# A change to a kernel

A Trainium2 kernel in Tile. Each change is traced through the code before it is run; then its result is given, and at the end why.

## The inputs

The reference program's inputs, by name, type and shape:

~~~text
L0_attn_x: float32 [16, 256, 128]
L0_attn_W_qkv: float32 [128, 384]
L0_attn_ln_gamma: float32 [8]
L0_attn_ln_beta: float32 [8]
L0_attn_W_proj: float32 [128, 128]
L0_attn_b_proj: float32 [128]
L0_ffn_Wqkv: float32 [6, 128, 3072]
L0_ffn_q_scale: float32 [6, 64]
L0_ffn_k_scale: float32 [6, 64]
L0_ffn_Wo: float32 [6, 1024, 128]
L0_ffn_ln_g: float32 [6, 128]
L0_ffn_ln_b: float32 [6, 128]
L0_ffn_W1: float32 [6, 128, 682]
L0_ffn_b1: float32 [6, 682]
L0_ffn_W2: float32 [6, 341, 128]
L0_ffn_b2: float32 [6, 128]
~~~

## The kernel

This version passes the check below. Parts that the changes do not touch are left out, as marked.

~~~python
from contextlib import ExitStack
import numpy as np
import concourse.bass as bass
import concourse.tile as tile
from concourse import mybir
from concourse.masks import make_identity
from concourse._compat import with_exitstack
F32 = mybir.dt.float32
FR = mybir.dt.float32r
HP = mybir.dt.float16
BF = mybir.dt.bfloat16
AF = mybir.ActivationFunctionType
ALU = mybir.AluOpType
AX = mybir.AxisListType
PSUM = bass.MemoryType.PSUM
DEPTH = 6
LAYERS = 6
WB = 2
NV = 3
LAG_S, LAG_A, LAG_W = 1, 2, 3
OFF_S, OFF_A, OFF_W, OFF_F = 0.2, 0.4, 0.5, 0.3
ACCUM = ((), ())
NB = 16
NG = 4
GB = 4
H = 16
EPS = 1e-5
QPRE = 2.0
KPRE = 4.0
VPRE = 16.0
WOPRE = 64.0
@with_exitstack
def kernel_body(
    ctx: ExitStack,
    tc: tile.TileContext,
    x_in,
    w0,
    g0,
# ... lines 39 to 44 left out
    wo,
    lng,
    lnb,
    w1,
# ... lines 49 to 56 left out
):
    nc = tc.nc
    V, S, G, T = nc.vector, nc.scalar, nc.gpsimd, nc.tensor
    dma = nc.sync.dma_start
    const = ctx.enter_context(tc.tile_pool(name="const", bufs=1))
    dpool = ctx.enter_context(tc.tile_pool(name="dram", bufs=1, space=bass.MemoryType.DRAM))
    ident = const.tile([128, 128], F32, name="ident")
    make_identity(nc, ident)
    identb = const.tile([128, 128], BF, name="identb")
    V.tensor_copy(identb, ident)
    onesm = const.tile([128, 128], F32, name="onesm")
    G.memset(onesm, 1.0 / 128.0)
    epst = const.tile([128, 1], F32, name="epst")
    G.memset(epst, EPS)
    tab = const.tile([128, 2, 2, 2, 64], F32, name="tab")
    dma(tab, tabs)
    gkt = const.tile([128, 1], F32, name="gkt")
    dma(gkt, gk)
    xg = [const.tile([128, GB, 2, 4, 32], F32, name=f"xg{g}") for g in range(NG)]
    r1d = [dpool.tile([128, 8, 128], F32, name=f"r1d{g}") for g in range(NG)]
    st0 = ExitStack()
    init = st0.enter_context(tc.tile_pool(name="init", bufs=1))
    maskf = init.tile([128, 2, 64], F32, name="maskf")
    dma(maskf, masks)
    maskb = const.tile([128, 2, 64], BF, name="maskb")
    V.tensor_copy(maskb, maskf)
    selm = const.tile([112, 16, 128], BF, name="selm")
    V.tensor_copy(selm[0:96], ident[0:96].unsqueeze(1).to_broadcast([96, 16, 128]))
    V.tensor_copy(selm[96:112], ident[0:16, 0:16].unsqueeze(2).to_broadcast([16, 16, 128]))
    masktf = init.tile([96, 2, 128], F32, name="masktf")
    dma(masktf, maskt)
    mts = [const.tile([112, 2, 128], BF, name=f"mt{n}") for n in range(NV)]
    for n in range(NV):
        V.tensor_copy(mts[n][0:96], masktf)
    st0.close()
    wpool = ctx.enter_context(tc.tile_pool(name="wpool", bufs=1))
    S.preload_act_table_set("natural_log_exp_and_others")
    def merge(parts):
        todo = []
        for off, n, gen in parts:
            for c in range(n):
                todo.append(((c + off) / n, len(todo), gen))
        for _, _, gen in sorted(todo, key=lambda e: e[:2]):
            next(gen, None)
    def first_attention(pool, ptp, pqp, psp0, pop, pyp):
        def rsqrt(dst, src, scale):
            n = dst.shape[1]
            a = pool.tile([128, n], F32, name=f"rqa{n}")
            b = pool.tile([128, n], F32, name=f"rqb{n}")
            V.tensor_scalar(b, src, scale, EPS, ALU.mult, ALU.add)
            S.activation(a, b, AF.Ln)
            S.activation(a, a, AF.Exp, scale=-0.5)
            V.tensor_tensor(b, b, a, ALU.mult)
            V.tensor_tensor(b, b, a, ALU.mult)
            V.tensor_scalar(b, b, -0.5, 1.5, ALU.mult, ALU.add)
            V.tensor_tensor(dst, b, a, ALU.mult)
        def row_stats(xt, pre):
            mu = pool.tile([128, 4], F32, name=f"{pre}mu")
            V.tensor_reduce(mu, xt, AX.X, ALU.add)
            V.tensor_scalar(mu, mu, -1.0 / 128.0, None, ALU.mult)
            rs = pool.tile([128, 4], F32, name=f"{pre}rs")
            sq = pool.tile([128, 128], F32, name="sq0")
            for t in range(4):
                S.activation(sq, xt[:, t], AF.Square, bias=mu[:, t : t + 1], accum_out=rs[:, t : t + 1])
            rsqrt(rs, rs, 1.0 / 128.0)
            return mu, rs
        w0r = pool.tile([128, 384], F32, name="w0r", bufs=1)
        dma(w0r, w0)
        wp = pool.tile([128, 2, 128], F32, name="wp", bufs=1)
        for c in range(2):
            dma(wp[c * 64 : c * 64 + 64], wp0)
        gam = pool.tile([128, 8], F32, name="gam", bufs=1)
        bet = pool.tile([128, 8], F32, name="bet", bufs=1)
        bpt = pool.tile([128, 128], F32, name="bpt", bufs=1)
# ... lines 131 to 133 left out
        pm = pqp.tile([128, 512], F32, name="pq")
        T.matmul(pm[:, 0:384], onesm, w0r, start=True, stop=True)
        V.tensor_tensor(w0r, w0r, pm[:, 0:384], ALU.subtract)
        w3 = w0r[:, 0:256].rearrange("p (h d) -> p h d", d=8)
        wm = pool.tile([128, 32], F32, name="wm", bufs=1)
        V.tensor_reduce(wm, w3, AX.X, ALU.add)
        V.tensor_scalar(wm, wm, 0.125, None, ALU.mult)
        V.tensor_tensor(w3, w3, wm.unsqueeze(2).to_broadcast([128, 32, 8]), ALU.subtract)
        w0hl = pool.tile([128, 2, 384], FR, name="w0hl", bufs=1)
        V.tensor_copy(w0hl[:, 0], w0r)
        V.tensor_tensor(w0hl[:, 1], w0r, w0hl[:, 0].bitcast(F32), ALU.subtract)
        NV0 = 12
        v0 = [pool.tile([128, 2, 8, 18], HP, name=f"v0_{t}", bufs=1) for t in range(NV0)]
# ... lines 147 to 149 left out
        U = {}
        class Unit:
            pass
        def x_rows(t, u, s):
            return t[2 * u : 2 * u + 2].rearrange("b (j t) c -> t (b j) c", j=2)[96 - 32 * s : 128 - 32 * s]
        def stage_load(u):
            e = U[u] = Unit()
            e.xt = pool.tile([128, 4, 128], F32, name="xt", bufs=5)
            for s in range(4):
                dma(e.xt[32 * s : 32 * s + 32], x_rows(x_in, u, s))
            _, e.rs = row_stats(e.xt, "a")
            e.rv = pool.tile([128, 4], F32, name="rv")
            V.tensor_scalar(e.rv, e.rs, VPRE, None, ALU.mult)
            yield
            e.xnt = pool.tile([128, 2, 4, 128], FR, name="xnt")
            pt = ptp.tile([128, 4, 128], F32, name="pt")
            for t in range(4):
                T.transpose(pt[:, t], e.xt[:, t], ident)
            S.copy(e.xnt[:, 0], pt)
            V.tensor_tensor(e.xnt[:, 1], pt, e.xnt[:, 0].bitcast(F32), ALU.subtract)
            G.tensor_tensor(e.xt, e.xt, bpt.unsqueeze(1).to_broadcast([128, 4, 128]), ALU.add)
            yield
        def stage_qkv(u):
            e = U[u]
            e.qk = pool.tile([128, 4, 256], F32, name="qk")
            for t in range(4):
                pq = pqp.tile([128, 512], F32, name="pq")
                for n, (a, b) in enumerate(((0, 0), (0, 1), (1, 0))):
                    T.matmul(pq[:, 0:384], e.xnt[:, a, t], w0hl[:, b], start=(n == 0), stop=(n == 2))
                S.activation(e.qk[:, t], pq[:, 0:256], AF.Copy, scale=e.rs[:, t : t + 1])
# ... lines 180 to 186 left out
            sq = pool.tile([128, 128, 8], F32, name="sqk")
            S.activation(sq, qk3, AF.Square)
            sm = pool.tile([128, 128], F32, name="sm")
# ... lines 190 to 195 left out
        def stage_heads(u):
            e = U[u]
            e.hl = []
            for s in range(2):
                src = e.qk[:, :, s * 128 : s * 128 + 128].rearrange("p t (h d) -> p t h d", d=8)
                hl = pool.tile([128, 4, 16, 4, 8], HP, name=f"hl{s}")
# ... lines 202 to 209 left out
                tr = pool.tile([128, 4, 4, 128], HP, name=f"tr{s}")
# ... lines 211 to 215 left out
        def stage_soft(u, n2):
            e = U[u]
            p0 = pool.tile([128, 2, 8, 128], F32, name="p0")
            for n in range(2):
                t = 2 * n2 + n
                for jj in range(2):
                    ps = psp0.tile([128, 4, 2, 64], F32, name="ps")
# ... lines 223 to 234 left out
                    nm = pool.tile([128, 8], F32, name="nm0", bufs=4)
# ... lines 236 to 245 left out
            for n in range(2):
                pf = p0[:, n]
                S.activation(pf, pf, AF.Exp)
                ph = pool.tile([128, 2, 8, 128], HP, name="ph")
                S.copy(ph[:, 0], pf)
                G.tensor_tensor(ph[:, 1], pf, ph[:, 0], ALU.subtract)
                e.pt[n] = pool.tile([128, 16, 128], HP, name="pt0", bufs=3)
                nc.sync.dma_start_transpose(e.pt[n], ph.rearrange("p l m k -> p (l m k)"))
                yield
        def stage_out(u, n2):
            e = U[u]
            for n in range(2):
# ... lines 258 to 260 left out
                o0 = pool.tile([128, 2, 8, 8], F32, name="o0")
                for c in range(2):
                    r = slice(64 * c, 64 * c + 64)
                    po = pop.tile([128, 8, 18], F32, name="po")
# ... lines 265 to 268 left out
                    rc = pool.tile([128, 8], F32, name="rc0")
# ... lines 270 to 279 left out
                py = pyp.tile([128, 512], F32, name="py")
                T.transpose(py[:, 0:128], o0.rearrange("p c a b -> p (c a b)"), ident)
                ot0 = pool.tile([128, 128], F32, name="ot0")
                S.copy(ot0, py[:, 0:128])
                py = pyp.tile([128, 512], F32, name="py")
                for c in range(2):
                    r = slice(64 * c, 64 * c + 64)
                    for hp in range(2):
# ... lines 288 to 293 left out
                        )
                V.scalar_tensor_tensor(e.xt[:, t], py[:, 0:128], 1.0 / VPRE, e.xt[:, t], ALU.mult, ALU.add)
                yield
        def stage_norm(u):
            e = U[u]
            g, hb = divmod(u, 2)
            dma(r1d[g][:, 4 * hb : 4 * hb + 4], e.xt)
            mu, rs = row_stats(e.xt, "b")
            xn = pool.tile([128, 4, 128], F32, name="xn")
            for t in range(4):
                V.tensor_scalar(xn[:, t], e.xt[:, t], mu[:, t : t + 1], rs[:, t : t + 1], ALU.add, ALU.mult)
            yield
            pt = ptp.tile([128, 4, 128], F32, name="pt")
            for t in range(4):
                T.transpose(pt[:, t], xn[:, t], ident)
            S.copy(xg[g].rearrange("p b j s t -> p (b j) (s t)")[:, 4 * hb : 4 * hb + 4], pt)
            yield
        NU = 8
        for k in range(2 * NU + 8):
            u, half = divmod(k, 2)
            parts = []
            if half == 0:
                if u < NU:
                    parts.append((0.1, 2, stage_load(u)))
                if 0 <= u - 2 < NU:
                    parts.append((0.3, 2, stage_heads(u - 2)))
            elif 0 <= u - 1 < NU:
                parts.append((0.2, 5, stage_qkv(u - 1)))
            m, n2 = divmod(k - 6, 2)
# ... lines 323 to 330 left out
            merge(parts)
    def layernorm_half(pool, dst, src):
        pm = psm.tile([128, 512], F32, name="pm")
        T.matmul(pm, onesm, src, start=True, stop=True)
        V.tensor_tensor(dst, src, pm, ALU.subtract)
        sq = pool.tile([128, 512], F32, name="ln_sq", bufs=1)
        S.activation(sq, dst, AF.Square)
        pm = psm.tile([128, 512], F32, name="pm")
        T.matmul(pm, onesm, sq, start=True, stop=True)
        S.activation(sq, pm, AF.Ln, bias=epst)
        S.activation(sq, sq, AF.Exp, scale=-0.5)
        V.tensor_tensor(dst, dst, sq, ALU.mult)
    with ExitStack() as st:
        fa = st.enter_context(tc.tile_pool(name="fa", bufs=2))
        fps = [
            st.enter_context(tc.tile_pool(name=f"fp{n}", bufs=k, space=PSUM)) for n, k in enumerate((1, 1, 3, 2, 1))
        ]
        first_attention(fa, *fps)
    psp = ctx.enter_context(tc.tile_pool(name="psp", bufs=3, space=PSUM))
    pss = ctx.enter_context(tc.tile_pool(name="pss", bufs=1, space=PSUM))
    psa = ctx.enter_context(tc.tile_pool(name="psa", bufs=1, space=PSUM))
    pso = ctx.enter_context(tc.tile_pool(name="pso", bufs=1, space=PSUM))
    psw = ctx.enter_context(tc.tile_pool(name="psw", bufs=1, space=PSUM))
    psm = ctx.enter_context(tc.tile_pool(name="psm", bufs=1, space=PSUM))
    keep = ctx.enter_context(tc.tile_pool(name="keep", bufs=1))
    work = ctx.enter_context(tc.tile_pool(name="work", bufs=WB))
    w2t = wpool.tile([128, 3, 128], F32, name="w2t")
    G.memset(w2t, 0.0)
    b1t = wpool.tile([128, 2, 3], F32, name="b1t")
    G.memset(b1t, 0.0)
    w1hl = wpool.tile([128, 2, 2, 384], FR, name="w1hl")
    wohl = wpool.tile([128, 2, 8, 128], HP, name="wohl")
    vec = wpool.tile([128, 3], F32, name="vec")
    wq = [wpool.tile([128, 2, 512], FR, name=f"wqkv{n}") for n in range(6)]
    vbs = [keep.tile([128, H, 65], F32, name=f"vb{n}") for n in range(NV)]
    for n in range(NV):
        G.memset(vbs[n][:, :, 64:65], 1.0 / VPRE)
    kas = [keep.tile([128, H * 160 + 32], HP, name=f"kas{n}") for n in range(NV)]
    kbs = [keep.tile([128, H * 80 + 32], HP, name=f"kbs{n}") for n in range(NV)]
    for n in range(NV):
        G.memset(kas[n], 0.0)
        G.memset(kbs[n], 0.0)
    tqs = {}
    def load_qkv(i, n):
        raw = work.tile([128, 512], F32, name="wraw", bufs=2)
        dma(raw, wqkv[i][:, n * 512 : n * 512 + 512])
        V.tensor_copy(wq[n][:, 0], raw)
        G.tensor_tensor(wq[n][:, 1], raw, wq[n][:, 0].bitcast(F32), ALU.subtract)
    def load_tq(i):
        tq = work.tile([128, 2, 2, 2, 64], F32, name="tq", bufs=2)
        for s, src in ((0, qsc), (1, ksc)):
            rep = work.tile([128, 64], F32, name="srep", bufs=1)
            dma(rep, src[i].partition_broadcast(128))
            for pt in range(2):
                V.tensor_tensor(tq[:, s, pt, 0], tab[:, s, pt, 0], rep, ALU.mult)
                for hf in range(2):
                    a, b = hf * 32, 32 - hf * 32
                    V.tensor_tensor(
                        tq[:, s, pt, 1, a : a + 32], tab[:, s, pt, 1, a : a + 32], rep[:, b : b + 32], ALU.mult
                    )
        tqs[i] = tq
    def load_wo(i):
        for hb in range(2):
            rawf = work.tile([128, 4, 128], F32, name="wraw", bufs=2)
            dma(rawf, wo[i][:, hb * 4 : hb * 4 + 4])
            S.activation(wohl[:, 0, hb * 4 : hb * 4 + 4], rawf, AF.Copy, scale=WOPRE)
            V.scalar_tensor_tensor(
                wohl[:, 1, hb * 4 : hb * 4 + 4], rawf, WOPRE, wohl[:, 0, hb * 4 : hb * 4 + 4], ALU.mult, ALU.subtract
            )
    def load_w1(i):
        for t in range(2):
            raw = work.tile([128, 512], F32, name="wraw", bufs=2)
            G.memset(raw[:, 341:384], 0.0)
            dma(raw[:, 0:341], w1[i][:, t * 341 : t * 341 + 341])
            V.tensor_copy(w1hl[:, 0, t], raw[:, 0:384])
            G.tensor_tensor(w1hl[:, 1, t], raw[:, 0:384], w1hl[:, 0, t].bitcast(F32), ALU.subtract)
    def load_w2(i):
        for n, (a, k) in enumerate(((0, 128), (128, 128), (256, 85))):
            dma(w2t[0:k, n], w2[i][a : a + k])
            for t in range(2):
                dma(b1t[0:k, t, n : n + 1], b1[i][t * 341 + a : t * 341 + a + k].rearrange("(f o) -> f o", o=1))
        for n, src in enumerate((lng, lnb, b2)):
            dma(vec[:, n : n + 1], src[i].rearrange("(f o) -> f o", o=1))
    def shifted(xs, x):
        S.copy(xs[0:64], x[0:64])
        S.copy(xs[64:128, :, :, :, 1:32], x[64:128, :, :, :, 0:31])
        S.copy(xs[64:128, :, :, 0:3, 0:1], x[64:128, :, :, 1:4, 31:32])
        S.copy(xs[64:128, :, 1, 3, 0:1], x[64:128, :, 0, 0, 31:32])
        G.memset(xs[64:128, :, 0, 3, 0:1], 0.0)
    tiles = {}
    class Tl:
        pass
    def stage_x(t):
# ... lines 424 to 426 left out
        d = tiles[t] = Tl()
        d.t, d.i, d.g, d.b, d.j = t, i, g, b, j
        if j == 0:
            xs = work.tile([128, 1, 2, 4, 32], F32, name="xsa")
            shifted(xs, xg[g][:, b : b + 1])
            xhl = work.tile([128, 2, 2, 128], FR, name="xhl", bufs=3)
            xb = xs.rearrange("p b j s t -> p (b j) (s t)")
            S.copy(xhl[:, 0], xb)
            V.tensor_tensor(xhl[:, 1], xb, xhl[:, 0].bitcast(F32), ALU.subtract)
            d.xhl = xhl
        else:
            d.xhl = tiles[t - 1].xhl
    def project(d, n):
        pp = psp.tile([128, 512], F32, name="pp")
        for q, (a, c) in enumerate(((0, 0), (0, 1), (1, 0))):
            T.matmul(pp, d.xhl[:, a, d.j], wq[n][:, c], start=(q == 0), stop=(q == 2))
        if d.t % 32 == 31 and d.i + 1 < LAYERS:
            load_qkv(d.i + 1, n)
        return pp
    def stage_p(t):
        d = tiles[t]
        tq = tqs[d.i]
        d.qt = work.tile([128, H, 128], HP, name="qt", bufs=3)
        d.ka, d.kb = kas[t % NV], kbs[t % NV]
        d.kat = d.ka[:, 0 : H * 160].rearrange("p (h k) -> p h k", k=160)
        d.kbt = d.kb[:, 0 : H * 80].rearrange("p (h k) -> p h k", k=160)
        for s in (1, 0):
            r = work.tile([128, 16], F32, name="r", bufs=3)
            mcs = []
            for hb in range(2):
                pp = project(d, 2 * s + hb)
                p3 = pp.rearrange("p (h d) -> p h d", d=64)
                p4 = pp.rearrange("p (h f d) -> p h f d", f=2, d=32)
                mc = work.tile([128, 8, 64], F32, name="mc", bufs=4)
                ms = work.tile([128, 8, 2, 32], F32, name="ms", bufs=2)
                V.tensor_tensor(mc, p3, tq[:, s, d.j, 0].unsqueeze(1).to_broadcast([128, 8, 64]), ALU.mult)
                V.tensor_tensor(
                    ms,
                    p4[:, :, ::-1, :],
                    tq[:, s, d.j, 1].rearrange("p (o f d) -> p o f d", o=1, f=2).to_broadcast([128, 8, 2, 32]),
                    ALU.mult,
                )
                sq = work.tile([128, 8, 64], F32, name="sq")
                if hb in ACCUM[s]:
                    for h in range(8):
                        S.activation(sq[:, h], p3[:, h], AF.Square, accum_out=r[:, hb * 8 + h : hb * 8 + h + 1])
                else:
                    S.activation(sq, p3, AF.Square)
                    V.tensor_reduce(r[:, hb * 8 : hb * 8 + 8], sq, AX.X, ALU.add)
                G.tensor_tensor(mc, mc, ms.rearrange("p h f d -> p h (f d)"), ALU.add)
                mcs.append(mc)
                if hb == 0:
                    yield
            V.tensor_scalar(r, r, 1e-24, None, ALU.max)
            S.activation(r, r, AF.Ln)
            S.activation(r, r, AF.Exp, scale=-0.5)
            for hb in range(2):
                mc = mcs[hb]
                rb = r[:, hb * 8 : hb * 8 + 8]
                G.tensor_tensor(mc, mc, rb.unsqueeze(2).to_broadcast([128, 8, 64]), ALU.mult)
                if s == 0:
                    hl = work.tile([128, 4, 4, 64], HP, name="qhl")
                    m4 = mc.rearrange("p (m a) d -> p m a d", a=2)
                    S.copy(hl[:, :, 0:4:3], m4)
                    G.tensor_tensor(hl[:, :, 1:3], m4, hl[:, :, 0:4:3], ALU.subtract)
                    nc.sync.dma_start_transpose(d.qt[:, hb * 8 : hb * 8 + 8], hl.rearrange("p m a d -> p (m a d)"))
                else:
                    ka = work.tile([128, 8, 2, 64], HP, name="ka")
                    kb = work.tile([128, 8, 64], HP, name="kb")
                    S.copy(ka, mc.unsqueeze(2).to_broadcast([128, 8, 2, 64]))
                    G.tensor_tensor(kb, mc, ka[:, :, 0], ALU.subtract)
                    nc.sync.dma_start_transpose(
                        d.kat[:, hb * 8 : hb * 8 + 8, 0:128], ka.rearrange("p h a d -> p (h a d)")
                    )
                    nc.sync.dma_start_transpose(d.kbt[:, hb * 4 : hb * 4 + 4, 0:128], kb.rearrange("p h d -> p (h d)"))
            yield
        d.vb = vbs[t % NV]
        for hb in range(2):
            pp = project(d, 4 + hb)
            S.copy(d.vb[:, hb * 8 : hb * 8 + 8, 0:64], pp.rearrange("p (h d) -> p h d", d=64))
            if hb:
                if d.j:
                    p = tiles[t - 1]
                    V.tensor_scalar(d.kat[:, :, 128:160], p.kat[:, :, 0:32], gkt, None, ALU.mult)
                    V.tensor_scalar(d.kbt[:, :, 128:160], p.kbt[:, :, 0:32], gkt, None, ALU.mult)
            yield
    def spans(d, u):
        if u == 0:
            return 0, 96
        return 64, (96 if d.j else 64)
    def stage_s(t):
        d = tiles[t]
        nm = work.tile([128, 2, 8], F32, name="nm", bufs=3)
        for u in range(2):
            ps = pss.tile([128, 8, 64], F32, name="ps")
            kind = int(u == 1 and d.j == 0)
            T.matmul(ps, identb, maskb[:, kind : kind + 1].to_broadcast([128, 8, 64]), start=True, stop=False)
            for m in range(8):
                for a in range(2):
                    for w in range(2):
                        h, r0, c0 = 2 * m + a, 64 * a + 32 * w, 64 * u + 32 * w
                        kn = 32 if c0 == 96 and d.j == 0 else 64
                        T.matmul(
                            ps[r0 : r0 + 32, m, 0:kn],
                            d.qt[:, h, c0 : c0 + 32],
                            d.kat[:, h, c0 : c0 + kn],
                            start=False,
                            stop=(m == 7),
                        )
            V.tensor_reduce(nm[:, u], ps, AX.X, ALU.max, negate=True)
            yield
        d.va = work.tile([128, H, 65], F32, name="va", bufs=2)
        dma(d.va[0:64], d.vb[64:128])
        if d.j:
            dma(d.va[64:96], tiles[t - 1].vb[0:32])
        pm = pss.tile([16, 128], F32, name="ps")
        T.transpose(pm, nm.rearrange("p c m -> p (c m)"), ident)
        d.mt = mts[t % NV]
        S.copy(d.mt[96:112], pm.unsqueeze(1).to_broadcast([16, 2, 128]))
        yield
    def stage_a(t):
        d = tiles[t]
        ohl = work.tile([128, 2, 2, 8, 64], HP, name="ohl", bufs=2)
        pts = {}
        def scores(u, a):
            k0, rows = spans(d, u)
            if a == 0:
                pts[u] = work.tile([96, 2, 8, 64], F32, name="pt", bufs=2)
            r0 = 64 * a
            pa = psa.tile([128, 8, 64], F32, name="pa")
            for f in range(3):
                for m in range(8):
                    h = 2 * m + a
                    q = d.qt[:, h, u * 64 : u * 64 + 64]
                    if f == 0:
                        w, q = selm[:, u * 8 + m], d.mt[:, u, r0 : r0 + 64]
                    elif f == 1:
                        c0 = h * 160 + k0
                        w = d.ka[:, c0 : c0 + 128]
                    else:
                        c0 = m * 160 + k0
                        w, q = d.kb[r0 : r0 + 64, c0 : c0 + 128], q[r0 : r0 + 64]
                    T.matmul(pa[:, m], w, q, start=(f == 0 and m == 0), stop=(f == 2 and m == 7))
            S.activation(pts[u][:rows, a], pa[:rows], AF.Exp)
        def values(u, mb):
            _, rows = spans(d, u)
            vv = d.va if u else d.vb
            po = pso.tile([128, 4, 65], F32, name="po")
            for m in range(4):
                for a in range(2):
                    mm = mb * 4 + m
                    T.matmul(
                        po[64 * a : 64 * a + 64, m],
                        pts[u][:rows, a, mm],
                        vv[:rows, mm * 2 + a],
                        start=True,
                        stop=True,
                    )
            rc = work.tile([128, 4], F32, name="rc", bufs=4)
            V.reciprocal(rc, po[:, :, 64])
            of = work.tile([128, 4, 64], F32, name="of", bufs=2)
            V.tensor_tensor(of, po[:, :, 0:64], rc.unsqueeze(2).to_broadcast([128, 4, 64]), ALU.mult)
            oh = ohl[:, 0, u, mb * 4 : mb * 4 + 4]
            S.copy(oh, of)
            V.tensor_tensor(ohl[:, 1, u, mb * 4 : mb * 4 + 4], of, oh, ALU.subtract)
        for f, *p in (
            (scores, 0, 0),
            (scores, 0, 1),
# ... lines 595 to 600 left out
        ):
            f(*p)
            if (f, *p) == (values, 1, 1):
                d.ot = work.tile([128, 2, 2, 4, 128], HP, name="ot", bufs=1)
                nc.sync.dma_start_transpose(
                    d.ot.rearrange("p l c m q -> p (l c m) q"), ohl.rearrange("p l c m d -> p (l c m d)")
                )
            yield
    def stage_w(t):
        d = tiles[t]
        py = psw.tile([128, 512], F32, name="pw")
        n = 0
        for pq in range(4):
            for hp in range(2):
                for l, e in ((0, 0), (0, 1), (1, 0)):
                    T.matmul(
                        py[:, 0:128].rearrange("p (c q) -> p c q", c=2),
                        wohl[:, e, pq * 2 + hp],
                        d.ot[:, l, :, pq, hp * 64 : hp * 64 + 64],
                        start=(n == 0),
                        stop=(n == 23),
                    )
                    n += 1
        xv = xg[d.g][:, d.b, d.j].rearrange("p s t -> p (s t)")
        V.scalar_tensor_tensor(xv, py[:, 0:128], 1.0 / (VPRE * WOPRE), xv, ALU.mult, ALU.add)
        if t % 32 == 31 and d.i + 1 < LAYERS:
            load_wo(d.i + 1)
        yield
    def stage_f(i, g):
        xhl = work.tile([128, 2, 1024], FR, name="xnhl", bufs=1)
        gt = work.tile([128, 3, 1024], F32, name="gt", bufs=1)
        for k in range(2):
            cols = slice(k * 512, k * 512 + 512)
            xs = work.tile([128, 2, 2, 4, 32], F32, name="xsf")
            shifted(xs, xg[g][:, 2 * k : 2 * k + 2])
            xf = xs.rearrange("p b j s t -> p (b j s t)")
            layernorm_half(work, xf, xf)
            S.activation(xf, xf, AF.Identity, bias=vec[:, 1:2], scale=vec[:, 0:1])
            S.copy(xhl[:, 0, cols], xf)
            G.tensor_tensor(xhl[:, 1, cols], xf, xhl[:, 0, cols].bitcast(F32), ALU.subtract)
            yield
        def proj(t, n, k):
            pm = psm.tile([128, 512], F32, name="pm")
            for q, (a, c) in enumerate(((0, 0), (0, 1), (1, 0))):
                T.matmul(
                    pm,
                    w1hl[:, c, t, n * 128 : n * 128 + 128],
                    xhl[:, a, k * 512 : k * 512 + 512],
                    start=(q == 0),
                    stop=(q == 2),
                )
            return pm
        for k in range(2):
            for n in range(3):
                pm = proj(1, n, k)
                S.activation(gt[:, n, k * 512 : k * 512 + 512], pm, AF.Identity, bias=b1t[:, 1, n : n + 1])
                if n < 2 or k < 1:
                    yield
        gf = gt.rearrange("p n t -> p (n t)")
        gi = S.activation(gf, gf, AF.Gelu)
        with tc.issue_after(gi.ins), tc.high_priority():
            S.preload_act_table_set("natural_log_exp_and_others")
        yield
        for k in range(2):
            for n in range(3):
                pm = proj(0, n, k)
                gv = gt[:, n, k * 512 : k * 512 + 512]
                V.scalar_tensor_tensor(gv, pm, b1t[:, 0, n : n + 1], gv, ALU.add, ALU.mult)
                yield
        if g == NG - 1 and i + 1 < LAYERS:
            load_w1(i + 1)
        xo = xg[g].rearrange("p b j s t -> p (b j s t)")
        for k in range(2):
            pm = psm.tile([128, 512], F32, name="pm")
            for n in range(3):
                T.matmul(pm, w2t[:, n], gt[:, n, k * 512 : k * 512 + 512], start=(n == 0), stop=(n == 2))
            xv = xo[:, k * 512 : k * 512 + 512]
            V.scalar_tensor_tensor(xv, pm, vec[:, 2:3], xv, ALU.add, ALU.add)
            if k and g == NG - 1 and i + 1 < LAYERS:
                load_w2(i + 1)
            yield
    total = LAYERS * 32
    if LAYERS:
# ... lines 684 to 688 left out
        load_w2(0)
    ffn = None
    for t in range(total + LAG_W + 10 if LAYERS else 0):
        if t == 0:
            stage_x(0)
# ... lines 694 to 712 left out
    for g in range(NG):
        r1 = work.tile([128, 8, 128], F32, name="ot", bufs=1)
        dma(r1, r1d[g])
        xo = xg[g].rearrange("p b j s t -> p (b j s t)")
        yt = work.tile([128, 8, 128], F32, name="pt")
        for hb in range(2):
            pm = psm.tile([128, 4, 128], F32, name="pm")
            for t in range(4):
                c0 = (hb * 4 + t) * 128
                T.transpose(pm[:, t], xo[:, c0 : c0 + 128], ident)
            V.tensor_tensor(yt[:, hb * 4 : hb * 4 + 4], pm, r1[:, hb * 4 : hb * 4 + 4], ALU.add)
        for s in range(4):
            dma(
                out[GB * g : GB * g + GB].rearrange("b (j t) c -> t (b j) c", j=2)[96 - 32 * s : 128 - 32 * s],
                yt[32 * s : 32 * s + 32],
            )
def _constants():
    f = np.float32
    half = np.arange(0, 64, 2, dtype=f)
    inv_freq = (f(1.0) / np.power(f(10000.0), (half / f(64)).astype(f))).astype(f)
    t = np.arange(256, dtype=f)
    ang = (t[:, None] * inv_freq[None, :]).astype(f)
    cos = np.cos(ang.astype(np.float64))
    sin = np.sin(ang.astype(np.float64))
    base = ((half + f(0.4 * 64)) / f(1.4 * 64)).astype(f).astype(np.float64)
    power = ((t - 128) / 16).astype(np.float64)
    scale = base[None, :] ** power[:, None]
    e = np.rint(4 * np.log2(base))
    tabs = np.zeros((128, 2, 2, 2, 64), f)
    order = np.concatenate([np.arange(32 * w, 32 * w + 32) for w in (3, 2, 1, 0)])
    for pt in range(2):
        rows = pt * 128 + order
        fr = 2.0 ** (e if pt == 0 else -e)
        for s in range(2):
            m = scale[rows] * fr * QPRE if s == 0 else KPRE / (scale[rows] * fr)
            tabs[:, s, pt, 0] = np.concatenate([cos[rows] * m, cos[rows] * m], -1)
            tabs[:, s, pt, 1] = np.concatenate([-sin[rows] * m, sin[rows] * m], -1)
    gk = np.tile((2.0 ** (2 * e)).astype(f), 4)[:, None]
    q = np.arange(32)[:, None]
    kk = np.arange(64)[None, :]
    ok = np.where(kk < 32, kk <= q, kk - 32 >= q)
    masks = np.zeros((128, 2, 64), f)
    masks[:, 0] = np.tile(np.where(ok, 0.0, -1e30), (4, 1))
    masks[:, 1] = masks[:, 0]
    for a in range(2):
        masks[a * 64 + 32 : a * 64 + 64, 1, 32:64] = -1e30
    maskt = np.zeros((96, 2, 128), f)
    for u in range(2):
        qq = order[u * 64 : u * 64 + 64]
        kk = order[0:96] if u == 0 else np.concatenate([order[64:128], np.arange(-32, 0)])
        ok = (qq[:, None] - 32 <= kk[None, :]) & (kk[None, :] <= qq[:, None])
        maskt[:, u] = np.tile(np.where(ok, 0.0, -1e30).T, (1, 2))
    return {"tabs": tabs, "masks": masks, "maskt": maskt, "gk": gk}
_INS = [
# ... lines 767 to 783 left out
_OUTS = [((16, 256, 128), "float32")]
def kernel(**inputs):
# ... lines 786 to 789 left out
    def add(name, a):
        a = np.ascontiguousarray(a)
        arrays[name] = a
        args.append(nc.dram_tensor(name, a.shape, mybir.dt.from_np(a.dtype), kind="ExternalInput").ap())
# ... lines 794 to 802 left out
    for i, (shape, dtype) in enumerate(_OUTS):
        dt = mybir.dt.from_np(np.dtype(dtype))
        args.append(nc.dram_tensor(f"out_{i}_dram", shape, dt, kind="ExternalOutput").ap())
# ... lines 806 to 811 left out
~~~

## The check

Each version is built for the chip and then run in the instruction-level simulator with its race detector on. The run must end, and the outputs must be finite and agree with the reference within bounds. A version can fail by a data race, a semaphore race, a deadlock, NaN or inf, wrong values, a read of memory that it has not written, or a refusal by the build. The simulator fills memory that was never written with NaN and refuses most reads of bytes that still belong to an earlier tile. Tile gives a tile its slot at its first write; tiles of one tag take their slots in the order in which the code first writes them, while other ready work may be reordered; a deadlock over slots is found when the kernel is built.

## Change 1, to the kernel above

~~~diff
--- before.py
+++ after.py
@@ -25,6 +25,7 @@
 GB = 4
 H = 16
 EPS = 1e-5
+CHUNKS = ((0, 128), (128, 128), (256, 85))
 QPRE = 2.0
 KPRE = 4.0
 VPRE = 16.0
@@ -72,7 +73,9 @@
     dma(tab, tabs)
     gkt = const.tile([128, 1], F32, name="gkt")
     dma(gkt, gk)
-    xg = [const.tile([128, GB, 2, 4, 32], F32, name=f"xg{g}") for g in range(NG)]
+    xg = [const.tile([128, GB, 257], F32, name=f"xg{g}") for g in range(NG)]
+    for g in range(NG):
+        G.memset(xg[g][64:128, :, 0:1], 0.0)
     r1d = [dpool.tile([128, 8, 128], F32, name=f"r1d{g}") for g in range(NG)]
     st0 = ExitStack()
     init = st0.enter_context(tc.tile_pool(name="init", bufs=1))
@@ -150,13 +153,10 @@
         U = {}
         class Unit:
             pass
-        def x_rows(t, u, s):
-            return t[2 * u : 2 * u + 2].rearrange("b (j t) c -> t (b j) c", j=2)[96 - 32 * s : 128 - 32 * s]
         def stage_load(u):
             e = U[u] = Unit()
             e.xt = pool.tile([128, 4, 128], F32, name="xt", bufs=5)
-            for s in range(4):
-                dma(e.xt[32 * s : 32 * s + 32], x_rows(x_in, u, s))
+            dma(e.xt, x_in[2 * u : 2 * u + 2].rearrange("b (j t) c -> t (b j) c", j=2))
             _, e.rs = row_stats(e.xt, "a")
             e.rv = pool.tile([128, 4], F32, name="rv")
             V.tensor_scalar(e.rv, e.rs, VPRE, None, ALU.mult)
@@ -306,7 +306,9 @@
             pt = ptp.tile([128, 4, 128], F32, name="pt")
             for t in range(4):
                 T.transpose(pt[:, t], xn[:, t], ident)
-            S.copy(xg[g].rearrange("p b j s t -> p (b j) (s t)")[:, 4 * hb : 4 * hb + 4], pt)
+            pb = pt.rearrange("p (b j) t -> p b (j t)", j=2)
+            S.copy(xg[g][0:64, 2 * hb : 2 * hb + 2, 0:256], pb[0:64])
+            S.copy(xg[g][64:128, 2 * hb : 2 * hb + 2, 1:257], pb[64:128])
             yield
         NU = 8
         for k in range(2 * NU + 8):
@@ -331,8 +333,10 @@
             merge(parts)
     def layernorm_half(pool, dst, src):
         pm = psm.tile([128, 512], F32, name="pm")
-        T.matmul(pm, onesm, src, start=True, stop=True)
-        V.tensor_tensor(dst, src, pm, ALU.subtract)
+        T.matmul(pm.rearrange("p (b t) -> p b t", b=2), onesm, src, start=True, stop=True)
+        V.tensor_tensor(
+            dst.rearrange("p (b t) -> p b t", b=2), src, pm.rearrange("p (b t) -> p b t", b=2), ALU.subtract
+        )
         sq = pool.tile([128, 512], F32, name="ln_sq", bufs=1)
         S.activation(sq, dst, AF.Square)
         pm = psm.tile([128, 512], F32, name="pm")
@@ -360,16 +364,14 @@
     G.memset(b1t, 0.0)
     w1hl = wpool.tile([128, 2, 2, 384], FR, name="w1hl")
     wohl = wpool.tile([128, 2, 8, 128], HP, name="wohl")
-    vec = wpool.tile([128, 3], F32, name="vec")
+    b2t = wpool.tile([128, 1], F32, name="b2t")
     wq = [wpool.tile([128, 2, 512], FR, name=f"wqkv{n}") for n in range(6)]
     vbs = [keep.tile([128, H, 65], F32, name=f"vb{n}") for n in range(NV)]
     for n in range(NV):
         G.memset(vbs[n][:, :, 64:65], 1.0 / VPRE)
     kas = [keep.tile([128, H * 160 + 32], HP, name=f"kas{n}") for n in range(NV)]
-    kbs = [keep.tile([128, H * 80 + 32], HP, name=f"kbs{n}") for n in range(NV)]
     for n in range(NV):
         G.memset(kas[n], 0.0)
-        G.memset(kbs[n], 0.0)
     tqs = {}
     def load_qkv(i, n):
         raw = work.tile([128, 512], F32, name="wraw", bufs=2)
@@ -397,26 +399,31 @@
             V.scalar_tensor_tensor(
                 wohl[:, 1, hb * 4 : hb * 4 + 4], rawf, WOPRE, wohl[:, 0, hb * 4 : hb * 4 + 4], ALU.mult, ALU.subtract
             )
+    def column(dst, src):
+        dma(dst, src.rearrange("(f o) -> f o", o=1))
     def load_w1(i):
+        gb = work.tile([128, 2], F32, name="gb", bufs=1)
+        column(gb[:, 0:1], lng[i])
+        column(gb[:, 1:2], lnb[i])
         for t in range(2):
             raw = work.tile([128, 512], F32, name="wraw", bufs=2)
             G.memset(raw[:, 341:384], 0.0)
             dma(raw[:, 0:341], w1[i][:, t * 341 : t * 341 + 341])
+            for n, (a, k) in enumerate(CHUNKS):
+                column(b1t[0:k, t, n : n + 1], b1[i][t * 341 + a : t * 341 + a + k])
+            pm = psm.tile([128, 512], F32, name="pm")
+            for n in range(3):
+                T.matmul(
+                    pm[:, n : n + 1], raw[:, n * 128 : n * 128 + 128], gb[:, 1:2], start=(n == 0), stop=(n == 2)
+                )
+            V.tensor_tensor(b1t[:, t], b1t[:, t], pm[:, 0:3], ALU.add)
+            V.tensor_scalar(raw[:, 0:384], raw[:, 0:384], gb[:, 0:1], None, ALU.mult)
             V.tensor_copy(w1hl[:, 0, t], raw[:, 0:384])
             G.tensor_tensor(w1hl[:, 1, t], raw[:, 0:384], w1hl[:, 0, t].bitcast(F32), ALU.subtract)
     def load_w2(i):
-        for n, (a, k) in enumerate(((0, 128), (128, 128), (256, 85))):
+        for n, (a, k) in enumerate(CHUNKS):
             dma(w2t[0:k, n], w2[i][a : a + k])
-            for t in range(2):
-                dma(b1t[0:k, t, n : n + 1], b1[i][t * 341 + a : t * 341 + a + k].rearrange("(f o) -> f o", o=1))
-        for n, src in enumerate((lng, lnb, b2)):
-            dma(vec[:, n : n + 1], src[i].rearrange("(f o) -> f o", o=1))
-    def shifted(xs, x):
-        S.copy(xs[0:64], x[0:64])
-        S.copy(xs[64:128, :, :, :, 1:32], x[64:128, :, :, :, 0:31])
-        S.copy(xs[64:128, :, :, 0:3, 0:1], x[64:128, :, :, 1:4, 31:32])
-        S.copy(xs[64:128, :, 1, 3, 0:1], x[64:128, :, 0, 0, 31:32])
-        G.memset(xs[64:128, :, 0, 3, 0:1], 0.0)
+        column(b2t, b2[i])
     tiles = {}
     class Tl:
         pass
@@ -427,13 +434,11 @@
         d = tiles[t] = Tl()
         d.t, d.i, d.g, d.b, d.j = t, i, g, b, j
         if j == 0:
-            xs = work.tile([128, 1, 2, 4, 32], F32, name="xsa")
-            shifted(xs, xg[g][:, b : b + 1])
-            xhl = work.tile([128, 2, 2, 128], FR, name="xhl", bufs=3)
-            xb = xs.rearrange("p b j s t -> p (b j) (s t)")
+            xhl = work.tile([128, 2, 2, 4, 32], FR, name="xhl", bufs=3)
+            xb = xg[g][:, b, 0:256].rearrange("p (j w t) -> p j w t", j=2, w=4)[:, :, ::-1]
             S.copy(xhl[:, 0], xb)
             V.tensor_tensor(xhl[:, 1], xb, xhl[:, 0].bitcast(F32), ALU.subtract)
-            d.xhl = xhl
+            d.xhl = xhl.rearrange("p a j s t -> p a j (s t)")
         else:
             d.xhl = tiles[t - 1].xhl
     def project(d, n):
@@ -447,9 +452,9 @@
         d = tiles[t]
         tq = tqs[d.i]
         d.qt = work.tile([128, H, 128], HP, name="qt", bufs=3)
-        d.ka, d.kb = kas[t % NV], kbs[t % NV]
+        d.qs = work.tile([128, H, 128], HP, name="qs", bufs=2)
+        d.ka = kas[t % NV]
         d.kat = d.ka[:, 0 : H * 160].rearrange("p (h k) -> p h k", k=160)
-        d.kbt = d.kb[:, 0 : H * 80].rearrange("p (h k) -> p h k", k=160)
         for s in (1, 0):
             r = work.tile([128, 16], F32, name="r", bufs=3)
             mcs = []
@@ -484,21 +489,15 @@
                 mc = mcs[hb]
                 rb = r[:, hb * 8 : hb * 8 + 8]
                 G.tensor_tensor(mc, mc, rb.unsqueeze(2).to_broadcast([128, 8, 64]), ALU.mult)
-                if s == 0:
-                    hl = work.tile([128, 4, 4, 64], HP, name="qhl")
-                    m4 = mc.rearrange("p (m a) d -> p m a d", a=2)
-                    S.copy(hl[:, :, 0:4:3], m4)
-                    G.tensor_tensor(hl[:, :, 1:3], m4, hl[:, :, 0:4:3], ALU.subtract)
-                    nc.sync.dma_start_transpose(d.qt[:, hb * 8 : hb * 8 + 8], hl.rearrange("p m a d -> p (m a d)"))
-                else:
-                    ka = work.tile([128, 8, 2, 64], HP, name="ka")
-                    kb = work.tile([128, 8, 64], HP, name="kb")
-                    S.copy(ka, mc.unsqueeze(2).to_broadcast([128, 8, 2, 64]))
-                    G.tensor_tensor(kb, mc, ka[:, :, 0], ALU.subtract)
-                    nc.sync.dma_start_transpose(
-                        d.kat[:, hb * 8 : hb * 8 + 8, 0:128], ka.rearrange("p h a d -> p (h a d)")
-                    )
-                    nc.sync.dma_start_transpose(d.kbt[:, hb * 4 : hb * 4 + 4, 0:128], kb.rearrange("p h d -> p (h d)"))
+                hl = work.tile([128, 8, 2, 64], HP, name="hl", bufs=4)
+                S.copy(hl[:, :, 0], mc)
+                G.tensor_tensor(hl[:, :, 1], mc, hl[:, :, 0], ALU.subtract)
+                hs = slice(hb * 8, hb * 8 + 8)
+                dst = d.kat[:, hs, 0:128] if s else d.qt[:, hs]
+                nc.sync.dma_start_transpose(dst, hl.rearrange("p h a d -> p (h a d)"))
+            if s == 0:
+                for a in range(2):
+                    dma(d.qs[64 * a : 64 * a + 64], d.qt[64 - 64 * a : 128 - 64 * a])
             yield
         d.vb = vbs[t % NV]
         for hb in range(2):
@@ -508,7 +507,6 @@
                 if d.j:
                     p = tiles[t - 1]
                     V.tensor_scalar(d.kat[:, :, 128:160], p.kat[:, :, 0:32], gkt, None, ALU.mult)
-                    V.tensor_scalar(d.kbt[:, :, 128:160], p.kbt[:, :, 0:32], gkt, None, ALU.mult)
             yield
     def spans(d, u):
         if u == 0:
@@ -547,7 +545,7 @@
     def stage_a(t):
         d = tiles[t]
         ohl = work.tile([128, 2, 2, 8, 64], HP, name="ohl", bufs=2)
-        pts = {}
+        pts, ofs = {}, {}
         def scores(u, a):
             k0, rows = spans(d, u)
             if a == 0:
@@ -557,15 +555,12 @@
             for f in range(3):
                 for m in range(8):
                     h = 2 * m + a
-                    q = d.qt[:, h, u * 64 : u * 64 + 64]
                     if f == 0:
                         w, q = selm[:, u * 8 + m], d.mt[:, u, r0 : r0 + 64]
-                    elif f == 1:
+                    else:
                         c0 = h * 160 + k0
                         w = d.ka[:, c0 : c0 + 128]
-                    else:
-                        c0 = m * 160 + k0
-                        w, q = d.kb[r0 : r0 + 64, c0 : c0 + 128], q[r0 : r0 + 64]
+                        q = (d.qt if f == 1 else d.qs)[:, h, u * 64 : u * 64 + 64]
                     T.matmul(pa[:, m], w, q, start=(f == 0 and m == 0), stop=(f == 2 and m == 7))
             S.activation(pts[u][:rows, a], pa[:rows], AF.Exp)
         def values(u, mb):
@@ -584,11 +579,13 @@
                     )
             rc = work.tile([128, 4], F32, name="rc", bufs=4)
             V.reciprocal(rc, po[:, :, 64])
-            of = work.tile([128, 4, 64], F32, name="of", bufs=2)
+            if mb == 0:
+                ofs[u] = work.tile([128, 8, 64], F32, name="of", bufs=2)
+            of = ofs[u][:, mb * 4 : mb * 4 + 4]
             V.tensor_tensor(of, po[:, :, 0:64], rc.unsqueeze(2).to_broadcast([128, 4, 64]), ALU.mult)
-            oh = ohl[:, 0, u, mb * 4 : mb * 4 + 4]
-            S.copy(oh, of)
-            V.tensor_tensor(ohl[:, 1, u, mb * 4 : mb * 4 + 4], of, oh, ALU.subtract)
+            if mb == 1:
+                S.copy(ohl[:, 0, u], ofs[u])
+                V.tensor_tensor(ohl[:, 1, u], ofs[u], ohl[:, 0, u], ALU.subtract)
         for f, *p in (
             (scores, 0, 0),
             (scores, 0, 1),
@@ -621,8 +618,12 @@
                         stop=(n == 23),
                     )
                     n += 1
-        xv = xg[d.g][:, d.b, d.j].rearrange("p s t -> p (s t)")
-        V.scalar_tensor_tensor(xv, py[:, 0:128], 1.0 / (VPRE * WOPRE), xv, ALU.mult, ALU.add)
+        yv = py[:, 0:128].rearrange("p (s t) -> p s t", t=32)
+        for a in range(2):
+            r = slice(64 * a, 64 * a + 64)
+            c0 = 128 * d.j + a
+            xv = xg[d.g][r, d.b, c0 : c0 + 128].rearrange("p (w t) -> p w t", t=32)[:, ::-1]
+            V.scalar_tensor_tensor(xv, yv[r], 1.0 / (VPRE * WOPRE), xv, ALU.mult, ALU.add)
         if t % 32 == 31 and d.i + 1 < LAYERS:
             load_wo(d.i + 1)
         yield
@@ -631,11 +632,8 @@
         gt = work.tile([128, 3, 1024], F32, name="gt", bufs=1)
         for k in range(2):
             cols = slice(k * 512, k * 512 + 512)
-            xs = work.tile([128, 2, 2, 4, 32], F32, name="xsf")
-            shifted(xs, xg[g][:, 2 * k : 2 * k + 2])
-            xf = xs.rearrange("p b j s t -> p (b j s t)")
-            layernorm_half(work, xf, xf)
-            S.activation(xf, xf, AF.Identity, bias=vec[:, 1:2], scale=vec[:, 0:1])
+            xf = work.tile([128, 512], F32, name="xsf")
+            layernorm_half(work, xf, xg[g][:, 2 * k : 2 * k + 2, 0:256])
             S.copy(xhl[:, 0, cols], xf)
             G.tensor_tensor(xhl[:, 1, cols], xf, xhl[:, 0, cols].bitcast(F32), ALU.subtract)
             yield
@@ -653,11 +651,11 @@
         for k in range(2):
             for n in range(3):
                 pm = proj(1, n, k)
-                S.activation(gt[:, n, k * 512 : k * 512 + 512], pm, AF.Identity, bias=b1t[:, 1, n : n + 1])
+                S.copy(gt[:, n, k * 512 : k * 512 + 512], pm)
                 if n < 2 or k < 1:
                     yield
-        gf = gt.rearrange("p n t -> p (n t)")
-        gi = S.activation(gf, gf, AF.Gelu)
+        for n in range(3):
+            gi = S.activation(gt[:, n], gt[:, n], AF.Gelu, bias=b1t[:, 1, n : n + 1])
         with tc.issue_after(gi.ins), tc.high_priority():
             S.preload_act_table_set("natural_log_exp_and_others")
         yield
@@ -669,13 +667,15 @@
                 yield
         if g == NG - 1 and i + 1 < LAYERS:
             load_w1(i + 1)
-        xo = xg[g].rearrange("p b j s t -> p (b j s t)")
         for k in range(2):
             pm = psm.tile([128, 512], F32, name="pm")
             for n in range(3):
                 T.matmul(pm, w2t[:, n], gt[:, n, k * 512 : k * 512 + 512], start=(n == 0), stop=(n == 2))
-            xv = xo[:, k * 512 : k * 512 + 512]
-            V.scalar_tensor_tensor(xv, pm, vec[:, 2:3], xv, ALU.add, ALU.add)
+            yv = pm.rearrange("p (b t) -> p b t", b=2)
+            for a in range(2):
+                r = slice(64 * a, 64 * a + 64)
+                xv = xg[g][r, 2 * k : 2 * k + 2, a : a + 256]
+                V.scalar_tensor_tensor(xv, yv[r], b2t[r], xv, ALU.add, ALU.add)
             if k and g == NG - 1 and i + 1 < LAYERS:
                 load_w2(i + 1)
             yield
@@ -713,19 +713,17 @@
     for g in range(NG):
         r1 = work.tile([128, 8, 128], F32, name="ot", bufs=1)
         dma(r1, r1d[g])
-        xo = xg[g].rearrange("p b j s t -> p (b j s t)")
         yt = work.tile([128, 8, 128], F32, name="pt")
         for hb in range(2):
             pm = psm.tile([128, 4, 128], F32, name="pm")
             for t in range(4):
-                c0 = (hb * 4 + t) * 128
-                T.transpose(pm[:, t], xo[:, c0 : c0 + 128], ident)
+                b, j = 2 * hb + t // 2, t % 2
+                for a in range(2):
+                    r = slice(64 * a, 64 * a + 64)
+                    c0 = 128 * j + a
+                    T.transpose(pm[:, t, r], xg[g][r, b, c0 : c0 + 128], ident[r, r])
             V.tensor_tensor(yt[:, hb * 4 : hb * 4 + 4], pm, r1[:, hb * 4 : hb * 4 + 4], ALU.add)
-        for s in range(4):
-            dma(
-                out[GB * g : GB * g + GB].rearrange("b (j t) c -> t (b j) c", j=2)[96 - 32 * s : 128 - 32 * s],
-                yt[32 * s : 32 * s + 32],
-            )
+        dma(out[GB * g : GB * g + GB].rearrange("b (j t) c -> t (b j) c", j=2), yt)
 def _constants():
     f = np.float32
     half = np.arange(0, 64, 2, dtype=f)
~~~

### Trace

1. Hunks in order.
- `CHUNKS`: a name for three row ranges.
- `xg`: [128, 4, 257] F32, column 0 of partitions 64–127 zeroed.
- `stage_load`: one DMA, tokens in natural order.
- `stage_norm`: two copies from PSUM `pt`, the upper half one column later.
- `layernorm_half`: `src` is a strided [128, 2, 256] view.
- `vec` becomes `b2t`; `kbs` removed.
- `load_w1` folds gamma and beta, writes `b1t`, uses tag `pm` and new `gb`; `load_w2` loads `b2t`; `shifted` removed.
- `stage_x`: reads `xg` with reversed 32-blocks.
- `stage_p`: new tags `qs` (2 slots), `hl` (4 slots); two swap DMAs; `kbt` carry removed.
- `scores`: pass `f == 2` uses `ka` and `qs`.
- `values`: `of` is [128, 8, 64] per `u`.
- `stage_w`, `stage_f`: update `xg` per half; bias moves into Gelu.
- Epilogue: two 64-row transposes per `t` into `pm`; one output DMA.

2. Layout of `xg`. Is every read column written? Partitions 0–63 hold token k at column k (0..255); partitions 64–127 hold it at k+1 (1..256), with column 0 from the memset. `stage_norm` with u = 0..7 gives g = 0..3, hb = 0, 1, so b = 0..3 in every group. Whole-height reads use `0:256`, giving token k below and token k−1 above, zero at k = 0, which is the shift `shifted` made. Half reads use `a : a + 256` or `128 * j + a`: for j = 1, a = 1, columns 129..256. Column 256 of the lower half is never written and never read.

3. Token order. `xb` uses `[:, :, ::-1]` on `w`, so s = 0 is block 3, matching `order` (3, 2, 1, 0) in `_constants`. In `stage_w`, `yv` block s meets `xv` block 3−s. For j = 0, a = 1 the update covers columns 1..128; column 128 feeds the j = 1 input, but `xhl` for both j is built once at `j == 0`, before `stage_w` of that tile. `r1d`, `yt` and `out` all use natural `(b j)` rows with t on partitions. Parts of `stage_qkv`, `stage_heads`, `stage_soft` and `stage_out` are left out; the printed lines carry no per-token table.

4. Operands. `xv`, `yv[r]` and `b2t[r]` all start at partition 0 or all at 64, with one PSUM tensor input each. The reversed step lies in a later dimension inside the row. GpSimd touches only SBUF tiles. `gt[:, n]` takes a [128, 1] bias, and Gelu(pm + b) is unchanged.

5. `load_w1`. W1ᵀ(γx + β) = (γW1)ᵀx + W1ᵀβ. The matmul reads unscaled `raw[:, n*128 : n*128+128]` against `gb[:, 1:2]`, then `raw` is scaled; Tile orders that write after the read. `raw` columns 0..340 come from the DMA, 341..383 from the memset. Does n = 1 add onto stale PSUM? The Trainium skill, "PSUM — Partial Sum Buffer", states that a first matmul clears the bits of the whole bank on its quadrants, and a later one overwrites where the bit is clear. Columns 1 and 2 are therefore overwritten. `b1t[85:128, t, 2]` starts at 0 and gains 0 from the zero columns. `load_w1(i + 1)` comes after both uses of `b1t` for g = 3 in `stage_f`, and the single `pm` slot is free between generator steps. The call for layer 0 lies in left-out lines.

6. Scores. `hl` flattens as (h, a, d), so after the transpose each head has hi on partitions 0–63 and lo on 64–127, for both q and k. Pass f = 1 gives khi·qhi + klo·qlo; `qs` swaps halves, so f = 2 gives khi·qlo + klo·qhi. The sum is the full product. `gk` repeats every 32 partitions, so the carry scales hi and lo rows alike. `stage_s` loses the cross terms in its maximum; that is only a shift, already rounded to BF in `mt`, and it cancels against column 64 of `po`. `qt[:, 0:16]` is written by both `hb` transposes before the swap DMAs read it.

7. Slots. `qs` has 2 slots and `LAG_A` is 2, so `qs(2)` needs the slot of `qs(0)`, freed after the last `scores` of tile 0. Those need `mt`, `ka`, `pa`, `pt` of tile 0 and earlier tiles, none of which waits on `qs(2)`. The same holds at t = 100 and t = 191: a stall, no cycle. The driver lines are left out. `hl` takes four tiles per `stage_p`, each freed by its own transpose. `of` takes two per tile, provided `values(u, 0)` precedes `values(u, 1)`; that list is partly left out.

8. Space, bytes per partition. Removed: `kbs` 7872, `qhl` 4096, `ka` 4096, `kb` 2048, `xsa` 2048, total 20160. Added: `qs` 8192, `hl` 8192, `of` 2048, `xg` about 64, `gb` a few, near 18500. The main phase shrinks, and PSUM pools keep their banks.

9. Epilogue. `pm` is [128, 4, 128] F32, 2048 bytes, one bank. For g = 0, hb = 0, t = 0: a = 0 reads `xg[0][0:64, 0, 0:128]` with `ident[0:64, 0:64]` and writes `pm[:, 0, 0:64]`; a = 1 reads `xg[0][64:128, 0, 1:129]` with `ident[64:128, 64:128]` and writes `pm[:, 0, 64:128]`. For g = 3, hb = 1, t = 3: b = 3, j = 1, columns 128:256 and 129:257. The values are the unshifted tokens, and all 512 columns are written before the add.

10. Can those two writes be in flight together? The Trainium skill, "TensorE: Matmul & The Clock Gate", states that a transpose is a matmul, that the row position follows the operands' start partition, and that matmuls in distinct row groups run concurrently, starting and ending in order. Here a = 0 is the row tile at 0, a = 1 the one at 64, both with K = 64. Both outputs span 128 partitions, so they share the bank on all four quadrants. The Trainium skill, "PSUM — Partial Sum Buffer", states that different row tiles may not access one bank at once, that software must separate them, and that such a pair with four or more columns raises the collision error; each write here has 64. The eight transposes stand back to back on TensorE, alternating row tiles, with disjoint columns and no other engine's instruction between them. Tile gives two TensorE writes queue order only. Nothing orders the pair, and the old form used one 128-row transpose per `t`.

11. Weighing. Steps 2 to 8 close on printed lines: layout, arithmetic, slots and space should hold. Step 10 stays open and recurs in every group of the epilogue. The expected first failure is a PSUM bank conflict between the two half transposes into `pm`, near the end of the run. A pass remains possible if the detector accepts queue order for this pair, since the values are right.

Verdict before the run: it fails with a data race (chance of passing: 33 in 100).

### Result

The version failed with a data race.

~~~text
PsumBankConflict: PSUM bank conflict (core 0): PE WRITE(pm_76905) and the earlier PE WRITE(pm_76905) both use PSUM bank 7, partitions 0-31, and nothing orders them: the earlier instruction is PE instruction #87808 and engine PE is only synchronized with PE instructions through #87807. PSUM collision: two Tensor Engine matmuls from different row tiles (stationary operands at SBUF partitions 0 and 64, tiling mode 64x128) write the same PSUM bank quadrant (partitions 0-127 and 0-127) without ordering. The PE array runs different row tiles of one tiling mode concurrently; on trn2 this is NRT error 1004 (PSUM_COLLISION) at 4 or more fp32 columns per matmul and silently wrong sums at 1-2 columns.
Prior Instruction I-76906 :  PE Matmult wait:S[Activation_49]>=4926 out=[dt.float32@pm_76905_set:[[512, 128], [1, 64]]] in=[dt.float32@ident_60_set:[[128, 64], [1, 64]], dt.float32@xg0_75_set:[[1028, 64], [1, 128]]] start_tensor_calc=True stop_tensor_calc=True is_transpose=True tile_size=(64, 128) tile_position=(0, 0) 
Current Instruction I-76907 :  PE Matmult out=[dt.float32@pm_76905_set+64:[[512, 128], [1, 64]]] in=[dt.float32@ident_60_set+8256:[[128, 64], [1, 64]], dt.float32@xg0_75_set+65793:[[1028, 64], [1, 128]]] start_tensor_calc=True stop_tensor_calc=True is_transpose=True tile_size=(64, 128) tile_position=(64, 0) 
~~~

## Trying a fix

Step 10 found this. `pm_76905` in bank 7 takes I-76906 from row tile (0, 0) and I-76907, at element offset 64, from row tile (64, 0), both spanning partitions 0-127. Here each row tile gets a bank of its own; `psp` is idle by the epilogue and supplies one.

~~~diff
--- before.py
+++ after.py
@@ -716,5 +716,5 @@
         yt = work.tile([128, 8, 128], F32, name="pt")
         for hb in range(2):
-            pm = psm.tile([128, 4, 128], F32, name="pm")
+            pms = (psp.tile([128, 4, 128], F32, name="pp"), psm.tile([128, 4, 128], F32, name="pm"))
             for t in range(4):
                 b, j = 2 * hb + t // 2, t % 2
@@ -722,6 +722,9 @@
                     r = slice(64 * a, 64 * a + 64)
                     c0 = 128 * j + a
-                    T.transpose(pm[:, t, r], xg[g][r, b, c0 : c0 + 128], ident[r, r])
-            V.tensor_tensor(yt[:, hb * 4 : hb * 4 + 4], pm, r1[:, hb * 4 : hb * 4 + 4], ALU.add)
+                    T.transpose(pms[a][:, t, r], xg[g][r, b, c0 : c0 + 128], ident[r, r])
+            hs = slice(hb * 4, hb * 4 + 4)
+            for a in range(2):
+                r = slice(64 * a, 64 * a + 64)
+                V.tensor_tensor(yt[:, hs, r], pms[a][:, :, r], r1[:, hs, r], ALU.add)
         dma(out[GB * g : GB * g + GB].rearrange("b (j t) c -> t (b j) c", j=2), yt)
 def _constants():
~~~

Row tile 0 writes only a `pp` bank and row tile 64 only the `pm` bank. Two adds read exactly the written columns and cover all 128 of each `yt` row. The tags keep 3 and 1 banks, so PSUM stays at 8. The adds release both slots without a cycle. The remaining risk is wrong values that the race hid, above all from the natural token order through the left-out first attention lines. Chance of passing: 88 in 100.

The patched version passed the check.

The run confirms that one bank per row tile removes the conflict and that the values hold in the simulator; it did not run on a chip. The patch cures the fault. Row tile 0 writes `pp` and row tile 64 writes `pm`, so they may still overlap. It gives up one whole add per `hb` for two half-width adds, and uses one of the three banks that `psp` already holds. Two `pp` tiles in place of the `pp` and `pm` pair would also give each row tile its own bank.

## Why change 1 failed

The rule stands in the Trainium skill, "PSUM — Partial Sum Buffer": different row tiles may not access one PSUM bank at the same time, and software must separate them. Before the change each `t` had a single 128-row transpose, so no such pair existed. A chip would be harmed: page and message agree on error 1004 from 4 columns, and these writes have 64 (not run).

The trace in hindsight. Step 10 decided it and holds. The space totals of step 8 recount to 20160 removed and 18496 added, plus 8 for `gb`. The doubt in step 11, whether the detector accepts queue order for this pair, is settled: it does not. Step 11 is wrong that steps 2 to 8 close on printed lines: steps 3, 5 and 7 rested on left-out lines (first-attention stages, the layer-0 load, the driver loop, the `values` order). Step 6 is inexact on the maximum in `stage_s`: the old one held khi·qlo but never klo·qhi, so the change drops one cross term and adds klo·qlo, which is still only a shift. The patched version alters only the epilogue and passes, so what those steps conclude holds in the simulator, and the check found no second fault.

To carry over. When matmuls or transposes run on different row tiles, as when a change splits a 128-row one into pieces that start at partitions 0 and 64, check whether two of them write the same PSUM bank and quadrant. Within one tiling mode, disjoint columns and TensorE queue order do not separate them; a PSUM tile per row tile does.
